# Two-layer graph-attention kernel: ordering of mask-buffer reuse on the vector engine in the first layer

A Trainium2 kernel in raw Bass, reviewed for correctness before it was run.

## The reference

~~~python
import numpy as np
import jax
import jax.numpy as jnp
def _softmax(x, axis=-1):
    return jax.nn.softmax(x, axis=axis)
def _gelu(x):
    return jax.nn.gelu(x, approximate=True)
def _silu(x):
    return jax.nn.silu(x)
def _sigmoid(x):
    return jax.nn.sigmoid(x)
def _layernorm(x, axis=-1, eps=1e-05):
    m = jnp.mean(x, axis=axis, keepdims=True)
    v = jnp.var(x, axis=axis, keepdims=True)
    return (x - m) / jnp.sqrt(v + eps)
def _scatter_add(tgt, idx, src, axis=0):
    return tgt.at[idx].add(src)
def _segment_sum(src, seg, n):
    return jax.ops.segment_sum(src, seg, n)
kernel_name = 'mk_adj_resnorm_d2_adj_r2_a4bab5'
def setup_inputs(seed: int=0):
    np.random.seed(seed)
    _w = jnp.asarray
    def _rec_inputs():
        import jax
        import jax.numpy as jnp
        _gk = jax.random.key(seed)
        x = -0.001003 + 1 * jax.random.normal(jax.random.fold_in(_gk, 1), (6144, 128), jnp.float32)
        _w = (1.0 + jnp.arange(6144, dtype=jnp.float32)) ** (-0.5)
        _w = _w / _w.mean()
        _pij = jnp.clip(0.000651042 * _w[:, None] * _w[None, :], 0.0, 1.0)
        _a = jax.random.uniform(jax.random.fold_in(_gk, 2), (6144, 6144)) < _pij
        adj = _a.astype(jnp.int32)
        return (x, adj)
    x, adj = _rec_inputs()
    def _L0_gnn_setup():
        import jax, jax.numpy as jnp
        import numpy as np
        M = 6144
        N = 6144
        D = 128
        TEMPERATURE = 0.07
        NEG_PAD = jnp.float32(-2 ** 32 + 1)
        key = jax.random.key(seed)
        k1, k2, k3, k4 = jax.random.split(key, 4)
        xx_anchor = jax.random.normal(k1, (M, D), dtype=jnp.float32)
        inp = jax.random.normal(k2, (N, D), dtype=jnp.float32)
        adj = (jax.random.uniform(k3, (M, N)) < 0.002).astype(jnp.int32)
        limit = jnp.sqrt(6.0 / (D + D)).astype(jnp.float32)
        weight = jax.random.uniform(k4, (D, D), minval=-limit, maxval=limit, dtype=jnp.float32)
        return {'xx_anchor': xx_anchor, 'input': inp, 'adj': adj, 'weight': weight}
    _L0_gnn_all = _L0_gnn_setup()
    _L0_gnn_in = {k: v for k, v in _L0_gnn_all.items() if k in ('input', 'weight')}
    del _L0_gnn_all
    def _L1_gnn_setup():
        import jax, jax.numpy as jnp
        import numpy as np
        N = 4096
        IN_F = 128
        OUT_F = 128
        ALPHA = 0.2
        NEG_INF = -9000000000000000.0
        key = jax.random.key(seed)
        k1, k2, k3, k4, k5 = jax.random.split(key, 5)
        mole_out = jax.random.normal(k1, (N, IN_F), dtype=jnp.float32)
        adj = jax.random.randint(k2, (N, N), 0, 2, dtype=jnp.int32)
        W = jax.random.normal(k3, (IN_F, OUT_F), dtype=jnp.float32) / np.sqrt(IN_F)
        a1 = jax.random.normal(k4, (OUT_F,), dtype=jnp.float32) / np.sqrt(2 * OUT_F)
        a2 = jax.random.normal(k5, (OUT_F,), dtype=jnp.float32) / np.sqrt(2 * OUT_F)
        return {'mole_out': mole_out, 'adj': adj, 'W': W, 'a1': a1, 'a2': a2}
    _L1_gnn_all = _L1_gnn_setup()
    _L1_gnn_in = {k: v for k, v in _L1_gnn_all.items() if k in ('W', 'a1', 'a2')}
    del _L1_gnn_all
    return {'x': x, 'adj': adj, 'L0_gnn_input': _L0_gnn_in['input'], 'L0_gnn_weight': _L0_gnn_in['weight'], 'L1_gnn_W': _L1_gnn_in['W'], 'L1_gnn_a1': _L1_gnn_in['a1'], 'L1_gnn_a2': _L1_gnn_in['a2']}
def reference(x, adj, L0_gnn_input, L0_gnn_weight, L1_gnn_W, L1_gnn_a1, L1_gnn_a2):
    import jax
    import jax.numpy as jnp
    def _L0_gnn_ref(xx_anchor, input, adj, weight):
        import jax, jax.numpy as jnp
        import numpy as np
        M = 6144
        N = 6144
        D = 128
        TEMPERATURE = 0.07
        NEG_PAD = jnp.float32(-2 ** 32 + 1)
        anchor_adj = jnp.einsum('md,de,ne->mn', xx_anchor, weight, input)
        scores = jnp.where(adj > 0, anchor_adj, NEG_PAD)
        atten = jax.nn.softmax(scores / TEMPERATURE, axis=1)
        return atten @ input
    def _L1_gnn_ref(mole_out, adj, W, a1, a2):
        import jax, jax.numpy as jnp
        import numpy as np
        N = 4096
        IN_F = 128
        OUT_F = 128
        ALPHA = 0.2
        NEG_INF = -9000000000000000.0
        Wh = mole_out @ W
        s1 = Wh @ a1
        s2 = Wh @ a2
        e = jax.nn.leaky_relu(s1[:, None] + s2[None, :], negative_slope=ALPHA)
        att = jnp.where(adj > 0, e, NEG_INF)
        att = jax.nn.softmax(att, axis=1)
        h_prime = att @ Wh
        return jax.nn.elu(h_prime)
    x = _layernorm(x + _L0_gnn_ref(x, L0_gnn_input, adj, L0_gnn_weight), axis=-1)
    x = _layernorm(x + _L1_gnn_ref(x, adj, L1_gnn_W, L1_gnn_a1, L1_gnn_a2), axis=-1)
    return x
_drawn_inputs = setup_inputs
def setup_inputs(seed=0):
    import zlib
    import numpy as np
    out = dict(_drawn_inputs(seed))
    spreads = {}
    factors = {}
    for name, (base, spread) in spreads.items():
        noise = np.random.default_rng([zlib.crc32(name.encode()), seed]).standard_normal(out[name].shape)
        drawn = base * np.exp(spread * noise) if base else spread * noise
        out[name] = jnp.asarray(drawn.astype(out[name].dtype))
    for name, factor in factors.items():
        out[name] = (out[name] * factor).astype(out[name].dtype)
    return out
~~~

## The kernel before

This version failed with a data race:

~~~text
RaceCondition: Single-core race (core 0)
WRITE(neg_mask) without proper synchronization with prior op READ(neg_mask) which is DVE instruction #41, but this WRITE is only synchronized with DVE instructions through #39.
Prior Instruction I-5059 : DVE TENSOR_TENSOR_REDUCE_ADD_MAX wait:S[scored]>=2 out=[dt.float32@rows_set+512:[[12336, 128], [1, 512]], dt.float32@part_max_set+1:[[12, 128], [1, 1]]] in=[dt.float32@ps_set+512:[[4096, 128], [1, 512]], dt.bfloat16@neg_mask_set+512:[[6144, 128], [1, 512]], -300000000000000000000000000000000000000, 1] isa_opcode=174 verify=True op_name=TENSOR_TENSOR_REDUCE_ADD_MAX rd1_en=True subdim=0 shape=CustomDveShape.TTSS imm2=0.0 row=1 perf_max=0 stateful=False 
Current Instruction I-5070 : DVE TensorScalarPtr wait:S[packed]>=3 out=[dt.bfloat16@neg_mask_set:[[6144, 128], [1, 1536]]] in=[dt.int32@adj_sb_set:[[6144, 128], [1, 1536]], 0, -1152921504606847000] op0=AluOpType.is_le reverse0=False op1=AluOpType.mult reverse1=False apply_transpose=False is_tensor_scalar_addr=False is_scalar_tensor_tensor=False is_tensor_tensor_scan=False negate_second_output=False  update:S[mask_set]++1
~~~

~~~python
import math
from contextlib import ExitStack
import concourse.bass as bass
from concourse import mybir
P = 128
CHUNK = 512
QUARTERS = 4
BITS = 16
LAG = 3
PT_SLOTS = 3
MASK_SLOTS = 4
TEMPERATURE = 0.07
SLOPE = 0.2
EPS = 1e-5
SPLIT_SCALE = 64.0
MASK_BIG = 2.0 ** 60
PROB_SHIFT = 14 * math.log(2.0)
ALU = mybir.AluOpType
ACT = mybir.ActivationFunctionType
AX_X = mybir.AxisListType.X
F32, F16, BF16 = mybir.dt.float32, mybir.dt.float16, mybir.dt.bfloat16
I32, U16 = mybir.dt.int32, mybir.dt.uint16
RMAX = bass.bass_isa.ReduceOp.max
def build(nc, x, adj, inp, w0, w1, a1, a2, out):
    N, D = x.shape
    NB = N // P
    C = N // CHUNK
    QW = N // QUARTERS
    QC = C // QUARTERS
    NBT = NB // BITS
    BPC = CHUNK // P
    NSB = 3 if C % 3 == 0 else 2
    P1_SLOTS = min(8, N // CHUNK)
    NG = N // CHUNK
    assert D == P and N % (BITS * P) == 0 and NB % 2 == 0 and NG % 2 == 0
    EXP_SCALE = 1.0 / (TEMPERATURE * SPLIT_SCALE * SPLIT_SCALE)
    with ExitStack() as ctx:
        def sb(name, shape, dt):
            return ctx.enter_context(nc.sbuf_tensor(name, shape, dt))
        def sem(name):
            return ctx.enter_context(nc.semaphore(name))
        ident = sb("ident", [P, P], F32)
        bit_weight = sb("bit_weight", [P, BITS, P], BF16)
        zT = sb("zT", [P, 2, N], F16)
        vals = sb("vals", [P, NB, 2 * P], F16)
        adj_sb = sb("adj_sb", [P, QUARTERS, QW], I32)
        neg_mask = sb("neg_mask", [P, QUARTERS, QW], BF16)
        rows = sb("rows", [P, 2 * N + NB], F32)
        pT_hi = sb("pT_hi", [P, PT_SLOTS, CHUNK], F16)
        pT_lo = sb("pT_lo", [P, PT_SLOTS, CHUNK], F16)
        adjT_bits = sb("adjT_bits", [P, NBT, N], U16)
        x1T = sb("x1T", [P, N], F32)
        w0_sb, w0T, w1_first, w1T = (x1T[:, i * P:(i + 1) * P] for i in range(4))
        a12 = sb("a12", [P, 2], F32)
        wa = sb("wa", [P, 2], F32)
        consts = sb("consts", [P, 8], F32)
        xq = sb("xq", [P, P], F32)
        xr = sb("xr", [P, 2, P], F32)
        xT_hi = sb("xT_hi", [P, 2, P], F16)
        xT_lo = sb("xT_lo", [P, 2, P], F16)
        part_max = sb("part_max", [P, C], F32)
        row_max = sb("row_max", [P, 1], F32)
        exp_bias = sb("exp_bias", [P, 2], F32)
        part_sum = sb("part_sum", [P, 2, QUARTERS], F32)
        small = sb("small", [P, 8], F32)
        att = sb("att", [P, 2 * P], F32)
        stats = sb("stats", [P, 6], F32)
        moments = sb("moments", [P, 2], F32)
        s_top = sb("s_top", [P, 2], F32)
        mean_x1 = sb("mean_x1", [P, 2], F32)
        ps = ctx.enter_context(nc.psum_tensor("ps", [P, 8, CHUNK], F32))
        SCORE0, PT0, PV, PACK, MISC = 0, 3, 5, 6, 7
        def scores_bank(c):
            return ps[:, SCORE0 + c % NSB, :]
        def row_chunk(par, c, w=CHUNK):
            return rows[:, par * N + c * w:par * N + (c + 1) * w]
        after_bits = bit_weight[:].bitcast(F32).rearrange("p g w -> p (g w)")
        s2 = after_bits[:, 0:4 * NB].rearrange("p (s b) -> p s b", s=4)
        mean_rep, mean_wh = after_bits[:, 4 * NB:4 * NB + P], after_bits[:, 4 * NB + P:4 * NB + 2 * P]
        at_f = 4 * NB + 2 * P
        w1_sb, wa1_rep = after_bits[:, at_f:at_f + P], after_bits[:, at_f + P:at_f + 2 * P]
        at_f += 2 * P
        den = after_bits[:, at_f:at_f + 4 * BPC].rearrange("p (s k) -> p s k", k=BPC)
        stats4 = after_bits[:, at_f + 16:at_f + 16 + 6 * BPC].rearrange("p (k s) -> p k s", s=6)
        moments4 = after_bits[:, at_f + 40:at_f + 40 + 2 * BPC].rearrange("p (k s) -> p k s", s=2)
        ve4, rstd4 = after_bits[:, at_f + 48:at_f + 52], after_bits[:, at_f + 52:at_f + 56]
        x1_stage = pT_hi[:].bitcast(F32).rearrange("p s w -> p (s w)")[:, 0:CHUNK]
        r_all = rows[:, 0:N]
        vals1 = rows[:, N:N + NB * (P + 1)].rearrange("p (b d) -> p b d", d=P + 1)
        p1 = adj_sb[:].bitcast(F32).rearrange("p q w -> p (q w)")
        masks = neg_mask[:].bitcast(U16).rearrange("p q w -> p (q w)")
        work = zT[:].bitcast(F32).rearrange("p q w -> p (q w)")
        def p1_slot(n):
            s = n % P1_SLOTS
            return p1[:, s * CHUNK:(s + 1) * CHUNK]
        def mask_slot(bit):
            s = bit % MASK_SLOTS
            return masks[:, s * NBT * CHUNK:(s + 1) * NBT * CHUNK].rearrange("p (b w) -> p b w", w=CHUNK)
        def work_buf(i):
            return work[:, i * CHUNK:(i + 1) * CHUNK].rearrange("p (k d) -> p k d", d=P)
        h1_w, h_w, hx_w, x1r_w = work_buf(0), work_buf(1), work_buf(2), work_buf(3)
        y_w = vals[:].bitcast(F32).rearrange("p b w -> p (b w)")[:, 0:2 * CHUNK].rearrange("p (s k d) -> p s k d", s=2, d=P)
        ex_w = vals[:].bitcast(F32).rearrange("p b w -> p (b w)")[:, 2 * CHUNK:3 * CHUNK].rearrange("p (k d) -> p k d", d=P)
        v_w = vals[:].bitcast(F32).rearrange("p b w -> p (b w)")[:, 3 * CHUNK:4 * CHUNK].rearrange("p (k d) -> p k d", d=P)
        weights_in = sem("weights_in")
        w1_in = sem("w1_in")
        inp_in = sem("inp_in")
        adj_in = [sem(f"adj_in{q}") for q in range(QUARTERS)]
        xq_in = sem("xq_in")
        xr_in = [sem(f"xr_in{i}") for i in range(2)]
        const_set = sem("const_set")
        ident_set = sem("ident_set")
        bitw_set = sem("bitw_set")
        wT_turned = sem("wT_turned")
        wT_copied = sem("wT_copied")
        wa_made = sem("wa_made")
        wa_copied = sem("wa_copied")
        wa1_spread = sem("wa1_spread")
        inp_turned = sem("inp_turned")
        inpT_copied = sem("inpT_copied")
        z_made = sem("z_made")
        z_hi = sem("z_hi")
        z_lo = sem("z_lo")
        vals_hi = sem("vals_hi")
        vals_lo = sem("vals_lo")
        x_turned, xT_hi_set, xT_lo_set = sem("x_turned"), sem("xT_hi_set"), sem("xT_lo_set")
        att_out = sem("att_out")
        max_set, bias_set = sem("max_set"), sem("bias_set")
        sum_set, inv_set, scaled_set = sem("sum_set"), sem("inv_set"), sem("scaled_set")
        u1_set, u_set, stats_set, moments_set = sem("u1_set"), sem("u_set"), sem("stats_set"), sem("moments_set")
        ve_set, rstd_set, x1_set = sem("ve_set"), sem("rstd_set"), sem("x1_set")
        x1_turned, x1T_set = sem("x1_turned"), sem("x1T_set")
        mask_set = sem("mask_set")
        exp_set = sem("exp_set")
        scored, masked = sem("scored"), sem("masked")
        turned, pT_hi_set, pT_lo_set, pv_done = sem("turned"), sem("pT_hi_set"), sem("pT_lo_set"), sem("pv_done")
        packed, bits_set = sem("packed"), sem("bits_set")
        s2_made, s2_copied, s_part, s_all = sem("s2_made"), sem("s2_copied"), sem("s_part"), sem("s_all")
        s2_shifted, e_set, d_set, d_col = sem("s2_shifted"), sem("e_set"), sem("d_set"), sem("d_col")
        s1_made, s1_clamped, r_set = sem("s1_made"), sem("s1_clamped"), sem("r_set")
        wh_made, vals1_set = sem("wh_made"), sem("vals1_set")
        mean_sum, mean_scaled, mean_repd, mean_made, mean_set = (
            sem("mean_sum"), sem("mean_scaled"), sem("mean_repd"), sem("mean_made"), sem("mean_set"))
        bits_open, p1_set, p1_used = sem("bits_open"), sem("p1_set"), sem("p1_used")
        x1_staged, acc_done = sem("x1_staged"), sem("acc_done")
        empty_set, den_set, inv1_set = sem("empty_set"), sem("den_set"), sem("inv1_set")
        h1_set, h_set, hneg_set, hx_set, ex_set = (
            sem("h1_set"), sem("h_set"), sem("hneg_set"), sem("hx_set"), sem("ex_set"))
        elu_set, v_set, stats4_set, moments4_set = sem("elu_set"), sem("v_set"), sem("stats4_set"), sem("moments4_set")
        ve4_set, rstd4_set, y_set, y_out = sem("ve4_set"), sem("rstd4_set"), sem("y_set"), sem("y_out")
        def after(eng, s, count):
            if not isinstance(count, int) or count > 0:
                eng.wait_ge(s, count)
        def alone(eng, s, count):
            if not isinstance(count, int):
                eng.to_reg(count)
            eng.wait_ge(ident_set, 1)
            eng.wait_ge(s, count)
        def at(k):
            return min(k, C - 1)
        def turn_of(t, c):
            return (1, c - LAG) if c >= LAG else (2, C - LAG + c)
        def tiles(eng, body):
            for t in (0, 1):
                body(t, t % 2, t)
            with eng.Fori(0, (NB - 4) // 2) as pair:
                for par in range(2):
                    body(2 * pair + 2 + par, par, None)
            for t in (NB - 2, NB - 1, NB, NB + 1):
                body(t, t % 2, t)
        def scores_of(known):
            return known is None or known < NB
        def turn_at(known, c):
            if known is None:
                return True
            off, _ = turn_of(known, c)
            return 0 <= known - off < NB
        def ends_tile(known):
            return known is None or known >= 2
        def groups(eng, body):
            for g in (0, 1, 2):
                body(g, g % 2, g)
            if NG > 4:
                with eng.Fori(0, (NG - 4) // 2) as pair:
                    for i in range(2):
                        body(2 * pair + 3 + i, (1 + i) % 2, None)
            for g in (NG - 1, NG):
                body(g, g % 2, g)
        block = ctx.enter_context(nc.Block())
        @block.sync
        def _(sp):
            inp_rows = inp.rearrange("(b p) d -> p b d", p=P)
            sp.dma_start(w0_sb, w0).then_inc(weights_in, 16)
            for q in range(QUARTERS):
                b = NB // QUARTERS
                dst = rows[:, q * b * P:(q + 1) * b * P].rearrange("p (b d) -> p b d", d=P)
                sp.dma_start(dst, inp_rows[:, q * b:(q + 1) * b, :]).then_inc(inp_in, 16)
            sp.dma_start(w1_first, w1).then_inc(weights_in, 16)
            sp.dma_start(a12[:, 0:1], a1.rearrange("(d a) -> d a", a=1)).then_inc(weights_in, 16)
            sp.dma_start(a12[:, 1:2], a2.rearrange("(d a) -> d a", a=1)).then_inc(weights_in, 16)
            def load_tile(t, par, known):
                if scores_of(known):
                    after(sp, x_turned, t)
                    sp.dma_start(xq[:], x[bass.ds(t * P, P), :]).then_inc(xq_in, 16)
                    for q in range(QUARTERS):
                        after(sp, mask_set, QUARTERS * (t - 1) + q + 1 if known != 0 else 0)
                        sp.dma_start(adj_sb[:, q, :], adj[bass.ds(t * P, P), q * QW:(q + 1) * QW]).then_inc(adj_in[q], 16)
                if known is None or 1 <= known <= NB:
                    after(sp, x1_turned, t - 2)
                    sp.dma_start(xr[:, 1 - par, :], x[bass.ds((t - 1) * P, P), :]).then_inc(xr_in[1 - par], 16)
            tiles(sp, load_tile)
            sp.wait_ge(packed, C * NB)
            sp.dma_start(w1_sb, w1).then_inc(w1_in, 16)
            def store_group(g, par, known):
                if known != 0:
                    after(sp, y_set, g)
                    sp.dma_start(out[bass.ds((g - 1) * CHUNK, CHUNK), :].rearrange("(k p) d -> p k d", p=P),
                                 y_w[:, 1 - par]).then_inc(y_out, 16)
            groups(sp, store_group)
            sp.wait_ge(y_out, 16 * NG)
        @block.gpsimd
        def _(pool):
            nc.gpsimd.memset(ident[:], 0.0).then_inc(const_set, 1)
            nc.gpsimd.memset(consts[:, 0:1], 65535.0).then_inc(const_set, 1)
            nc.gpsimd.memset(consts[:, 4:8], -0.5).then_inc(const_set, 1)
            pool.wait_ge(const_set, 3)
            nc.gpsimd.affine_select(out=ident[:], in_=ident[:], compare_op=ALU.not_equal, fill=1.0, base=0,
                                    pattern=[[-1, P]], channel_multiplier=1).then_inc(ident_set, 1)
            def tile_rstd(t, par, known):
                if ends_tile(known):
                    pool.wait_ge(ve_set, t - 1)
                    nc.gpsimd.tensor_tensor(small[:, 4:5], small[:, 3:4], consts[:, 4:5], ALU.pow).then_inc(rstd_set, 1)
            tiles(pool, tile_rstd)
            pool.wait_ge(s_part, 1)
            nc.gpsimd.partition_all_reduce(s_top[:, 1:2], s_top[:, 0:1], P, RMAX).then_inc(s_all, 1)
            def group_side(g, par, known):
                if known is None or known < NG:
                    if known is None or known > 0:
                        pool.wait_ge(acc_done, g)
                    pool.wait_ge(x1T_set, NB)
                    nc.gpsimd.tensor_copy(x1_stage, x1T[:, bass.ds(g * CHUNK, CHUNK)]).then_inc(x1_staged, 1)
                if known != 0:
                    if known is None or known >= 2:
                        alone(pool, ex_set, g - 1)
                    alone(pool, h_set, g)
                    nc.gpsimd.tensor_scalar(h1_w, h_w, 0.0, None, ALU.min).then_inc(hneg_set, 1)
                    nc.gpsimd.tensor_scalar(hx_w, h_w, 0.0, -1.0, ALU.max, ALU.add).then_inc(hx_set, 1)
                    pool.wait_ge(ex_set, g)
                    pool.wait_ge(hx_set, g)
                    nc.gpsimd.tensor_tensor(ex_w, hx_w, ex_w, ALU.add).then_inc(elu_set, 1)
                    pool.wait_ge(elu_set, g)
                    if known is None or known >= 2:
                        pool.wait_ge(y_set, g - 1)
                    nc.gpsimd.tensor_tensor(v_w, ex_w, x1r_w, ALU.add).then_inc(v_set, 1)
                    pool.wait_ge(ve4_set, g)
                    nc.gpsimd.tensor_tensor(rstd4, ve4, consts[:, 4:4 + BPC], ALU.pow).then_inc(rstd4_set, 1)
            groups(pool, group_side)
        @block.tensor
        def _(pe):
            pe.wait_ge(ident_set, 1)
            pe.wait_ge(weights_in, 64)
            nc.tensor.transpose(ps[:, MISC, 0:P], w0_sb, ident[:])
            nc.tensor.transpose(ps[:, MISC, P:2 * P], w1_first, ident[:]).then_inc(wT_turned, 1)
            pe.wait_ge(wT_copied, 1)
            nc.tensor.matmul(ps[:, PACK, 0:2], w1T, a12[:], start=True, stop=True).then_inc(wa_made, 1)
            def turn_inp(c):
                pe.wait_ge(inp_in, 16 * QUARTERS)
                after(pe, inpT_copied, c - 1)
                for b in range(BPC):
                    mm = nc.tensor.transpose(ps[:, c % 2, b * P:(b + 1) * P],
                                             rows[:, (c * BPC + b) * P:(c * BPC + b + 1) * P], ident[:])
                mm.then_inc(inp_turned, 1)
            turn_inp(0)
            for c in range(C):
                if c + 1 < C:
                    turn_inp(c + 1)
                pe.wait_ge(inpT_copied, c + 1)
                after(pe, z_lo, c - 1)
                nc.tensor.matmul(ps[:, 2 + c % 2, :], w0T, row_chunk(1, c), start=True, stop=True).then_inc(z_made, 1)
            def turn_x(t, par):
                pe.wait_ge(xq_in, 16 * (t + 1))
                after(pe, x1T_set, t - 3)
                nc.tensor.transpose(ps[:, MISC, 0:P], xq[:], ident[:]).then_inc(x_turned, 1)
            turn_x(0, 0)
            pe.wait_ge(z_lo, C)
            pe.wait_ge(vals_lo, QUARTERS)
            pe.wait_ge(bitw_set, BITS)
            pe.wait_ge(wa_copied, 1)
            def attend(t_of, bc):
                n = C * t_of + bc
                pe.wait_ge(pT_lo_set, n + 1)
                if bc == 0:
                    after(pe, att_out, t_of)
                acc = ps[:, PV, 0:2 * P]
                s = bc % PT_SLOTS
                for b in range(BPC):
                    jb = bc * BPC + b
                    cols = slice(b * P, (b + 1) * P)
                    nc.tensor.matmul(acc, pT_hi[:, s, cols], vals[:, jb, :], start=(jb == 0), stop=False,
                                     skip_group_check=True)
                    mm = nc.tensor.matmul(acc[:, P:2 * P], pT_lo[:, s, cols], vals[:, jb, 0:P], start=False,
                                          stop=(jb == NB - 1), skip_group_check=True)
                mm.then_inc(pv_done, 1)
            def tile_steps(t, par, known):
                for c in range(C):
                    if turn_at(known, c):
                        off, bc = turn_of(t, c)
                        pb = par if off == 2 else 1 - par
                        n = C * (t - off) + bc
                        pe.wait_ge(exp_set, QUARTERS * (t - off) + bc // QC + 1)
                        after(pe, pT_lo_set, n - 1)
                        for b in range(BPC):
                            mm = nc.tensor.transpose(ps[:, PT0 + bc % 2, b * P:(b + 1) * P],
                                                     rows[:, pb * N + bc * CHUNK + b * P:pb * N + bc * CHUNK + (b + 1) * P],
                                                     ident[:])
                        mm.then_inc(turned, 1)
                    if scores_of(known):
                        if c == 0:
                            pe.wait_ge(xT_lo_set, t + 1)
                        after(pe, masked, C * t + c + 1 - NSB)
                        cols = slice(c * CHUNK, (c + 1) * CHUNK)
                        nc.tensor.matmul(scores_bank(c), xT_hi[:, par, :], zT[:, 0, cols], start=True, stop=False)
                        nc.tensor.matmul(scores_bank(c), xT_hi[:, par, :], zT[:, 1, cols], start=False, stop=False)
                        nc.tensor.matmul(scores_bank(c), xT_lo[:, par, :], zT[:, 0, cols], start=False,
                                         stop=True).then_inc(scored, 1)
                    if c == 0:
                        if known is None or turn_at(known - 1, C - 1) and known >= 1:
                            off, bc = turn_of(t, C - 1)
                            attend(t - off - 1, bc)
                    elif turn_at(known, c - 1):
                        off, bc = turn_of(t, c - 1)
                        attend(t - off, bc)
                    if scores_of(known):
                        pe.wait_ge(mask_set, QUARTERS * t + c // QC + 1)
                        for jb in range(c * BPC, (c + 1) * BPC):
                            bt, g = jb // BITS, jb % BITS
                            if jb == 0:
                                after(pe, bits_set, t)
                            w = jb * P - (c // QC) * QW
                            mm = nc.tensor.matmul(ps[:, PACK, bt * P:(bt + 1) * P], neg_mask[:, c // QC, w:w + P],
                                                  bit_weight[:, g, :], start=(g == 0), stop=(g == BITS - 1))
                        mm.then_inc(packed, 1)
                    if c == at(5) and (known is None or known < NB - 1):
                        turn_x(t + 1, 1 - par)
                    if c == at(11) and ends_tile(known):
                        pe.wait_ge(x1_set, t - 1)
                        pe.wait_ge(xT_lo_set, t + 2 if known is None else min(known + 2, NB))
                        nc.tensor.transpose(ps[:, MISC, P:2 * P], xr[:, par, :], ident[:]).then_inc(x1_turned, 1)
            tiles(pe, tile_steps)
            pe.wait_ge(x1T_set, NB)
            for jb in range(NB):
                mm = nc.tensor.matmul(ps[:, 0, jb:jb + 1], x1T[:, jb * P:(jb + 1) * P], wa[:, 1:2], start=True, stop=True)
            mm.then_inc(s2_made, 1)
            pe.wait_ge(s_all, 1)
            pe.wait_ge(wa1_spread, 1)
            pe.wait_ge(w1_in, 16)
            for c in range(C):
                after(pe, s1_clamped, c - 1)
                nc.tensor.matmul(ps[:, 1 + c % 2, :], wa1_rep, x1T[:, c * CHUNK:(c + 1) * CHUNK],
                                 start=True, stop=True).then_inc(s1_made, 1)
            for jb in range(NB):
                after(pe, vals1_set, jb - 3)
                nc.tensor.matmul(ps[:, 4 + jb % 4, 0:P], x1T[:, jb * P:(jb + 1) * P], w1_sb,
                                 start=True, stop=True).then_inc(wh_made, 1)
            pe.wait_ge(mean_repd, 1)
            nc.tensor.matmul(ps[:, 3, 0:P], mean_rep, w1_sb, start=True, stop=True).then_inc(mean_made, 1)
            pe.wait_ge(mean_set, 1)
            pe.wait_ge(vals1_set, NB)
            pe.wait_ge(d_col, 1)
            def group_products(g, par, known):
                if known is not None and known >= NG:
                    return
                after(pe, h1_set, g - 1)
                for n in range(NB):
                    bit, bt = n // NBT, n % NBT
                    pe.wait_ge(p1_set, NB * g + n + 1)
                    for k in range(BPC):
                        mm = nc.tensor.matmul(ps[:, 4 * par + k, 0:P + 1], p1_slot(n)[:, k * P:(k + 1) * P],
                                              vals1[:, bt * BITS + bit, :], start=(n == 0), stop=(n == NB - 1))
                    mm.then_inc(p1_used, 1)
                pe.wait_ge(x1_staged, g + 1)
                for k in range(BPC):
                    mm = nc.tensor.transpose(ps[:, 4 * par + k, 2 * P:3 * P], x1_stage[:, k * P:(k + 1) * P], ident[:])
                mm.then_inc(acc_done, 1)
            groups(pe, group_products)
        @block.scalar
        def _(act):
            act.wait_ge(wT_turned, 1)
            nc.scalar.copy(w0T, ps[:, MISC, 0:P])
            nc.scalar.copy(w1T, ps[:, MISC, P:2 * P]).then_inc(wT_copied, 1)
            inp_v = rows[:, 0:N].rearrange("p (b d) -> p b d", d=P)
            for c in range(C):
                act.wait_ge(inp_turned, c + 1)
                nc.scalar.copy(row_chunk(1, c), ps[:, c % 2, :]).then_inc(inpT_copied, 1)
                act.wait_ge(z_made, c + 1)
                nc.scalar.activation(zT[:, 0, c * CHUNK:(c + 1) * CHUNK], ps[:, 2 + c % 2, :], ACT.Copy,
                                     scale=SPLIT_SCALE).then_inc(z_hi, 1)
                if c % QC == 0:
                    b = slice(c // QC * (NB // QUARTERS), (c // QC + 1) * (NB // QUARTERS))
                    nc.scalar.activation(vals[:, b, 0:P], inp_v[:, b, :], ACT.Copy, scale=SPLIT_SCALE).then_inc(vals_hi, 1)
            def xT_high(t, par):
                act.wait_ge(x_turned, t + 1)
                nc.scalar.activation(xT_hi[:, par, :], ps[:, MISC, 0:P], ACT.Copy, scale=SPLIT_SCALE).then_inc(xT_hi_set, 1)
            xT_high(0, 0)
            def bits_out(t):
                act.wait_ge(packed, C * (t + 1))
                nc.scalar.activation(adjT_bits[:, :, bass.ds(t * P, P)],
                                     ps[:, PACK, 0:NBT * P].rearrange("p (b w) -> p b w", w=P), ACT.Identity,
                                     bias=consts[:, 0:1], scale=-1.0).then_inc(bits_set, 1)
            def tile_steps(t, par, known):
                for c in range(C):
                    if c == 0 and (known is None or 1 <= known <= NB):
                        bits_out(t - 1)
                    if turn_at(known, c):
                        off, bc = turn_of(t, c)
                        n = C * (t - off) + bc
                        act.wait_ge(turned, n + 1)
                        after(act, pv_done, n + 1 - PT_SLOTS)
                        nc.scalar.copy(pT_hi[:, bc % PT_SLOTS, :], ps[:, PT0 + bc % 2, :]).then_inc(pT_hi_set, 1)
                    if c % QC == 0 and (known is None or 1 <= known <= NB):
                        q = c // QC
                        act.wait_ge(bias_set, t)
                        if known is None or known >= 3:
                            act.wait_ge(sum_set, t - 2)
                        nc.scalar.activation(row_chunk(1 - par, q, QW), row_chunk(1 - par, q, QW), ACT.Exp,
                                             bias=exp_bias[:, 1 - par:2 - par], scale=EXP_SCALE,
                                             accum_out=part_sum[:, 1 - par, q:q + 1]).then_inc(exp_set, 1)
                    if c == at(5) and (known is None or known < NB - 1):
                        xT_high(t + 1, 1 - par)
                    if c == at(11) and ends_tile(known):
                        act.wait_ge(x1_turned, t - 1)
                        nc.scalar.copy(x1T[:, bass.ds((t - 2) * P, P)], ps[:, MISC, P:2 * P]).then_inc(x1T_set, 1)
            tiles(act, tile_steps)
            act.wait_ge(s2_shifted, 1)
            nc.scalar.activation(s2[:, 2, :], s2[:, 1, :], ACT.Exp, scale=1.0 - SLOPE).then_inc(e_set, 1)
            nc.scalar.activation(s2[:, 3, :], s2[:, 1, :], ACT.Exp, scale=SLOPE).then_inc(d_set, 1)
            act.wait_ge(d_set, 1)
            for c in range(C):
                act.wait_ge(s1_clamped, c + 1)
                nc.scalar.activation(r_all[:, c * CHUNK:(c + 1) * CHUNK], r_all[:, c * CHUNK:(c + 1) * CHUNK], ACT.Exp,
                                     scale=-(1.0 - SLOPE)).then_inc(r_set, 1)
            for jb in range(NB):
                act.wait_ge(wh_made, jb + 1)
                nc.scalar.activation(vals1[:, jb, 0:P], ps[:, 4 + jb % 4, 0:P], ACT.Copy,
                                     scale=s2[:, 3, jb:jb + 1]).then_inc(vals1_set, 1)
            def group_end(g, par, known):
                if known == 0:
                    return
                act.wait_ge(acc_done, g)
                act.wait_ge(inv1_set, g)
                if known is None or known >= 2:
                    act.wait_ge(v_set, g - 1)
                for k in range(BPC):
                    nc.scalar.activation(h1_w[:, k, :], ps[:, 4 * (1 - par) + k, 0:P], ACT.Copy, scale=den[:, 2, k:k + 1])
                nc.scalar.copy(x1r_w, ps[:, 4 * (1 - par):4 * (1 - par) + BPC, 2 * P:3 * P]).then_inc(h1_set, 1)
                act.wait_ge(hneg_set, g)
                nc.scalar.activation(ex_w, h1_w, ACT.Exp).then_inc(ex_set, 1)
            groups(act, group_end)
        @block.vector
        def _(dve):
            dve.wait_ge(ident_set, 1)
            for g in range(BITS):
                nc.vector.tensor_scalar(bit_weight[:, g, :], ident[:], -(2.0 ** g) / MASK_BIG, None,
                                        ALU.mult).then_inc(bitw_set, 1)
            dve.wait_ge(wa_made, 1)
            nc.vector.tensor_copy(wa[:], ps[:, PACK, 0:2]).then_inc(wa_copied, 1)
            inp_v = rows[:, 0:N].rearrange("p (b d) -> p b d", d=P)
            for c in range(C):
                dve.wait_ge(z_hi, c + 1)
                cols = slice(c * CHUNK, (c + 1) * CHUNK)
                nc.vector.scalar_tensor_tensor(out=zT[:, 1, cols], in0=ps[:, 2 + c % 2, :], scalar=SPLIT_SCALE,
                                               in1=zT[:, 0, cols], op0=ALU.mult, op1=ALU.subtract).then_inc(z_lo, 1)
                if c % QC == 0:
                    b = slice(c // QC * (NB // QUARTERS), (c // QC + 1) * (NB // QUARTERS))
                    dve.wait_ge(vals_hi, c // QC + 1)
                    nc.vector.scalar_tensor_tensor(out=vals[:, b, P:2 * P], in0=inp_v[:, b, :], scalar=SPLIT_SCALE,
                                                   in1=vals[:, b, 0:P], op0=ALU.mult, op1=ALU.subtract).then_inc(vals_lo, 1)
            def xT_low(t, par):
                dve.wait_ge(xT_hi_set, t + 1)
                nc.vector.scalar_tensor_tensor(out=xT_lo[:, par, :], in0=ps[:, MISC, 0:P], scalar=SPLIT_SCALE,
                                               in1=xT_hi[:, par, :], op0=ALU.mult, op1=ALU.subtract).then_inc(xT_lo_set, 1)
            def make_mask(t, q, known):
                dve.wait_ge(adj_in[q], 16 * (t + 1))
                after(dve, packed, C * (t - 1) + (q + 1) * QC if known != 0 else 0)
                nc.vector.tensor_scalar(neg_mask[:, q, :], adj_sb[:, q, :], 0.0, -MASK_BIG, ALU.is_le,
                                        ALU.mult).then_inc(mask_set, 1)
            xT_low(0, 0)
            dve.wait_ge(vals_lo, QUARTERS)
            for q in range(QUARTERS - 1):
                make_mask(0, q, 0)
            def tile_steps(t, par, known):
                for c in range(C):
                    if c == LAG + 1 and ends_tile(known):
                        dve.wait_ge(pv_done, C * (t - 1))
                        after(dve, u_set, t - 2)
                        nc.vector.tensor_copy(att[:], ps[:, PV, 0:2 * P]).then_inc(att_out, 1)
                    if scores_of(known):
                        dve.wait_ge(mask_set, QUARTERS * t + c // QC + 1)
                        after(dve, turned, C * (t - 2) + c + 1 if known is None or known >= 2 else 0)
                        w = (c % QC) * CHUNK
                        if c == 0:
                            after(dve, max_set, t)
                        alone(dve, scored, C * t + c + 1)
                        nc.vector.tensor_tensor_reduce(row_chunk(par, c), scores_bank(c),
                                                       neg_mask[:, c // QC, w:w + CHUNK], 1.0, -3.0e38, ALU.add,
                                                       ALU.max, part_max[:, c:c + 1]).then_inc(masked, 1)
                    if turn_at(known, c):
                        off, bc = turn_of(t, c)
                        n = C * (t - off) + bc
                        dve.wait_ge(pT_hi_set, n + 1)
                        s = bc % PT_SLOTS
                        nc.vector.tensor_tensor(pT_lo[:, s, :], ps[:, PT0 + bc % 2, :], pT_hi[:, s, :],
                                                ALU.subtract).then_inc(pT_lo_set, 1)
                    if c % QC == 0:
                        if c == 0 and scores_of(known):
                            make_mask(t, QUARTERS - 1, known)
                        elif c > 0 and (known is None or known < NB - 1):
                            make_mask(t + 1, c // QC - 1, None)
                    if c == at(5) and (known is None or known < NB - 1):
                        xT_low(t + 1, 1 - par)
                    if ends_tile(known):
                        if c == at(4):
                            nc.vector.reduce_sum(small[:, 0:1], part_sum[:, par, :], AX_X).then_inc(sum_set, 1)
                            dve.wait_ge(sum_set, t - 1)
                            nc.vector.reciprocal(small[:, 1:2], small[:, 0:1]).then_inc(inv_set, 1)
                        if c == at(5):
                            dve.wait_ge(inv_set, t - 1)
                            nc.vector.tensor_scalar(small[:, 2:3], small[:, 1:2], 1.0 / SPLIT_SCALE, None,
                                                    ALU.mult).then_inc(scaled_set, 1)
                        if c == at(6):
                            dve.wait_ge(scaled_set, t - 1)
                            dve.wait_ge(att_out, t - 1)
                            dve.wait_ge(xr_in[par], 16 * (t // 2) if isinstance(t, int) else 8 * (t - par))
                            nc.vector.scalar_tensor_tensor(out=xr[:, par, :], in0=att[:, 0:P], scalar=small[:, 2:3],
                                                           in1=xr[:, par, :], op0=ALU.mult, op1=ALU.add).then_inc(u1_set, 1)
                        if c == at(7):
                            dve.wait_ge(u1_set, t - 1)
                            nc.vector.scalar_tensor_tensor(out=xr[:, par, :], in0=att[:, P:2 * P], scalar=small[:, 2:3],
                                                           in1=xr[:, par, :], op0=ALU.mult, op1=ALU.add).then_inc(u_set, 1)
                        if c == at(8):
                            dve.wait_ge(u_set, t - 1)
                            nc.vector.bn_stats(stats[:], xr[:, par, :]).then_inc(stats_set, 1)
                            alone(dve, stats_set, t - 1)
                            nc.vector.bn_aggr(moments[:], stats[:]).then_inc(moments_set, 1)
                        if c == at(9):
                            dve.wait_ge(moments_set, t - 1)
                            nc.vector.tensor_scalar(small[:, 3:4], moments[:, 1:2], EPS, None, ALU.add).then_inc(ve_set, 1)
                        if c == at(10):
                            dve.wait_ge(rstd_set, t - 1)
                            nc.vector.tensor_scalar(xr[:, par, :], xr[:, par, :], moments[:, 0:1], small[:, 4:5], ALU.subtract,
                                                    ALU.mult).then_inc(x1_set, 1)
                    if c == C - 1 and scores_of(known):
                        dve.wait_ge(masked, C * (t + 1))
                        nc.vector.reduce_max(row_max[:], part_max[:], AX_X).then_inc(max_set, 1)
                        dve.wait_ge(max_set, t + 1)
                        after(dve, exp_set, QUARTERS * (t - 1) if known is None or known >= 2 else 0)
                        nc.vector.tensor_scalar(exp_bias[:, par:par + 1], row_max[:], -EXP_SCALE, PROB_SHIFT, ALU.mult,
                                                ALU.add).then_inc(bias_set, 1)
            tiles(dve, tile_steps)
            dve.wait_ge(packed, C * NB)
            dve.wait_ge(wa_copied, 1)
            nc.vector.tensor_scalar(wa1_rep, ident[:], 0.0, wa[:, 0:1], ALU.mult, ALU.add).then_inc(wa1_spread, 1)
            dve.wait_ge(s2_made, 1)
            nc.vector.tensor_copy(s2[:, 0, :], ps[:, 0, 0:NB]).then_inc(s2_copied, 1)
            dve.wait_ge(s2_copied, 1)
            nc.vector.reduce_max(s_top[:, 0:1], s2[:, 0, :], AX_X).then_inc(s_part, 1)
            dve.wait_ge(s_all, 1)
            nc.vector.tensor_scalar(s2[:, 1, :], s2[:, 0, :], s_top[:, 1:2], None, ALU.subtract).then_inc(s2_shifted, 1)
            for c in range(C):
                dve.wait_ge(s1_made, c + 1)
                nc.vector.tensor_scalar(r_all[:, c * CHUNK:(c + 1) * CHUNK], ps[:, 1 + c % 2, :], s_top[:, 1:2], 0.0,
                                        ALU.add, ALU.max).then_inc(s1_clamped, 1)
            dve.wait_ge(x1T_set, NB)
            nc.vector.reduce_sum(mean_x1[:, 0:1], x1T[:], AX_X).then_inc(mean_sum, 1)
            dve.wait_ge(mean_sum, 1)
            nc.vector.tensor_scalar(mean_x1[:, 1:2], mean_x1[:, 0:1], 1.0 / N, None, ALU.mult).then_inc(mean_scaled, 1)
            dve.wait_ge(mean_scaled, 1)
            nc.vector.tensor_scalar(mean_rep, ident[:], 0.0, mean_x1[:, 1:2], ALU.mult, ALU.add).then_inc(mean_repd, 1)
            dve.wait_ge(d_set, 1)
            nc.vector.tensor_copy(vals1[:, :, P:P + 1], s2[:, 3, :].rearrange("p (b a) -> p b a", a=1)).then_inc(d_col, 1)
            dve.wait_ge(mean_made, 1)
            nc.vector.tensor_copy(mean_wh, ps[:, 3, 0:P]).then_inc(mean_set, 1)
            dve.wait_ge(mean_set, 1)
            dve.wait_ge(r_set, C)
            dve.wait_ge(packed, C * NB)
            dve.wait_ge(bits_set, NB)
            def open_bits(g, bit):
                nc.vector.tensor_scalar(mask_slot(bit), adjT_bits[:, :, bass.ds(g * CHUNK, CHUNK)], bit, 1,
                                        ALU.logical_shift_right, ALU.bitwise_and).then_inc(bits_open, 1)
            def group_end(g, par, known, n):
                banks = slice(4 * (1 - par), 4 * (1 - par) + BPC)
                if n == 1:
                    dve.wait_ge(acc_done, g)
                    col = ps[:, banks, P:P + 1]
                    e3 = den[:, 0, :].rearrange("p (k a) -> p k a", a=1)
                    nc.vector.tensor_scalar(e3, col, 0.0, None, ALU.is_equal).then_inc(empty_set, 1)
                    dve.wait_ge(empty_set, g)
                    nc.vector.tensor_tensor(den[:, 1, :].rearrange("p (k a) -> p k a", a=1), col, e3,
                                            ALU.add).then_inc(den_set, 1)
                if n == 2:
                    dve.wait_ge(den_set, g)
                    nc.vector.reciprocal(den[:, 2, :], den[:, 1, :]).then_inc(inv1_set, 1)
                if n == 5:
                    dve.wait_ge(h1_set, g)
                    if known is None or known >= 2:
                        dve.wait_ge(hx_set, g - 1)
                    for k in range(BPC):
                        op = nc.vector.scalar_tensor_tensor(out=h_w[:, k, :], in0=mean_wh, scalar=den[:, 0, k:k + 1],
                                                            in1=h1_w[:, k, :], op0=ALU.mult, op1=ALU.add)
                    op.then_inc(h_set, 1)
                if n == 11:
                    dve.wait_ge(v_set, g)
                    for k in range(BPC):
                        op = nc.vector.bn_stats(stats4[:, k, :], v_w[:, k, :])
                    op.then_inc(stats4_set, 1)
                if n == 12:
                    alone(dve, stats4_set, g)
                    for k in range(BPC):
                        op = nc.vector.bn_aggr(moments4[:, k, :], stats4[:, k, :])
                    op.then_inc(moments4_set, 1)
                if n == 13:
                    dve.wait_ge(moments4_set, g)
                    nc.vector.tensor_scalar(ve4.rearrange("p (k a) -> p k a", a=1), moments4[:, :, 1:2], EPS, None,
                                            ALU.add).then_inc(ve4_set, 1)
                if n == 15:
                    dve.wait_ge(rstd4_set, g)
                    if known is None or known >= 3:
                        dve.wait_ge(y_out, 16 * (g - 2))
                    for k in range(BPC):
                        op = nc.vector.tensor_scalar(y_w[:, 1 - par, k, :], v_w[:, k, :], moments4[:, k, 0:1],
                                                     rstd4[:, k:k + 1], ALU.subtract, ALU.mult)
                    op.then_inc(y_set, 1)
            def group_weights(g, par, known):
                active = known is None or known < NG
                if active:
                    open_bits(g, 0)
                for n in range(NB):
                    bit, bt = n // NBT, n % NBT
                    if active:
                        if bt == 0 and bit + 1 < BITS:
                            open_bits(g, bit + 1)
                        dve.wait_ge(bits_open, BITS * g + bit + 1)
                        after(dve, p1_used, NB * g + n + 1 - P1_SLOTS)
                        jb = bt * BITS + bit
                        nc.vector.scalar_tensor_tensor(out=p1_slot(n), in0=r_all[:, bass.ds(g * CHUNK, CHUNK)],
                                                       scalar=s2[:, 2, jb:jb + 1], in1=mask_slot(bit)[:, bt, :],
                                                       op0=ALU.max, op1=ALU.mult).then_inc(p1_set, 1)
                    if known != 0:
                        group_end(g, par, known, n)
            groups(dve, group_weights)
def kernel(x, adj, L0_gnn_input, L0_gnn_weight, L1_gnn_W, L1_gnn_a1, L1_gnn_a2):
    import numpy as np
    import concourse.bacc as bacc
    from concourse.bass_utils import run_bass_kernel_spmd
    nc = bacc.Bacc("TRN2", target_bir_lowering=False, num_devices=1)
    given = {"x": x, "adj": adj, "inp": L0_gnn_input, "w0": L0_gnn_weight, "w1": L1_gnn_W, "a1": L1_gnn_a1,
             "a2": L1_gnn_a2}
    arrays = {name: np.ascontiguousarray(a) for name, a in given.items()}
    aps = [nc.dram_tensor(name, a.shape, mybir.dt.from_np(a.dtype), kind="ExternalInput").ap()
           for name, a in arrays.items()]
    out = nc.dram_tensor("out", arrays["x"].shape, F32, kind="ExternalOutput").ap()
    build(nc, *aps, out)
    result = run_bass_kernel_spmd(nc, [arrays], core_ids=[0])
    return result.results[0]["out"]
~~~

## The change

The kernel computes two residual graph-attention layers over a 6144-node adjacency. The first layer streams 48 row tiles through a software pipeline, and the second works in 12 column groups from a bit-packed transposed adjacency. `neg_mask` is built per quarter by the vector engine, added to the scores by `tensor_tensor_reduce`, and also packed into bits by the tensor engine. The change makes `make_mask` wait on `masked` as well as `packed`, so a quarter is rewritten only after the vector engine's own reads and the tensor engine's reads of the previous tile have completed.

~~~diff
--- before.py
+++ after.py
@@ -480,8 +480,9 @@
                 nc.vector.scalar_tensor_tensor(out=xT_lo[:, par, :], in0=ps[:, MISC, 0:P], scalar=SPLIT_SCALE,
                                                in1=xT_hi[:, par, :], op0=ALU.mult, op1=ALU.subtract).then_inc(xT_lo_set, 1)
             def make_mask(t, q, known):
                 dve.wait_ge(adj_in[q], 16 * (t + 1))
+                after(dve, masked, C * (t - 1) + (q + 1) * QC if known != 0 else 0)
                 after(dve, packed, C * (t - 1) + (q + 1) * QC if known != 0 else 0)
                 nc.vector.tensor_scalar(neg_mask[:, q, :], adj_sb[:, q, :], 0.0, -MASK_BIG, ALU.is_le,
                                         ALU.mult).then_inc(mask_set, 1)
             xT_low(0, 0)
~~~

## The check

The check is the build for the chip, then a run in the instruction-level simulator with its race detector on. The run must end, and the outputs must be finite and agree with the reference within bounds. The ways it can end:

A. it passes
B. a data race: two accesses to the same memory (SBUF, PSUM or DRAM) that nothing orders, a PSUM bank conflict among them
C. a semaphore race: a wait that different increments can meet, or an increment or clear that is not ordered with a wait and can change what the wait sees
D. deadlock or hang: instructions wait on each other for ever, whether the build finds the cycle, the simulator stops, or the run times out
E. NaN or inf turns up in an output or on the way
F. wrong values: finite, but they differ from the reference by more than the check allows
G. a read of memory that was never written or still holds another tile's data, or an access out of bounds
H. the build refuses the kernel: no space, an operand or instruction that the hardware rules do not allow, or a check of the builder such as low-precision accumulation
I. the chip stops the program with an error

## The review, before the run

Numbers used: NB=48, C=12, QC=3, NSB=3, NBT=3, NG=12.

**The changed wait.** In tile t at c=3(q+1), `make_mask(t + 1, c // QC - 1, None)` waits for `masked` ≥ 12t+c. That is chunk c-1, the last reader of quarter q. Chunk c's reduce has already been issued, but it reads quarter q+1.

At c=0, `make_mask(t, QUARTERS - 1, known)` waits for 12t, which is every reduce of the previous tile. Tile 0 passes `known == 0` and skips the wait.

The old report fits this. Chunk 3's `scored` wait proves only `masked` ≥ 1, so chunk 1's read was still open. With `masked` ≥ 3, chunks 0 to 2 are complete.

The increments waited for always precede the wait in the vector queue, so the wait cannot block for ever. `masked` has a single in-order producer. `packed` still covers the tensor engine's reads of the same quarter.

**Other first-layer vector hazards.**
- `part_max`: `after(dve, max_set, t)` precedes chunk 0.
- `rows`: `turned` ≥ 12(t-2)+c+1 covers the transpose of the old chunk, and that transpose waited for `exp_set`.
- `att`, `small`, `stats`, `moments`, `xr`: each step waits on its predecessor's semaphore. Those self-waits also cover tiles 48 and 49, where no `tensor_tensor_reduce` runs.
- `exp_bias`: guarded by `exp_set` ≥ 4(t-1).
- `part_sum`: guarded by `sum_set` ≥ t-2.

**PSUM.**
- Score banks rotate by three against `masked`.
- PT banks wait for `pT_lo_set` ≥ n-1, after both readers.
- PV waits for `att_out`, and PACK waits for `bits_set`.
- MISC is held by `xT_lo_set` before the x1 transpose and by `x1T_set` before `turn_x`.
- Phase two inherits order through `x1T_set` = 48, `mean_set` and `vals1_set`.

**Pipeline progress.** The attend of tile t-2's chunk 11 runs in tensor step 3. The vector copy at step 4 waits for `pv_done` = 12(t-1). The tensor engine's step-4 attend then waits for `att_out` = t-1. No cycle forms. The `adj_in[q]`, `xq_in` and `xr_in[i]` semaphores each have one transfer in flight, while `weights_in` and `inp_in` are waited at their totals.

**Mask slots in layer two.** At n=3b, `open_bits(g, b+1)` overwrites bit b-3, last read at n-7. The preceding `bits_open` wait proves that the opening of bit b-1 is complete. That opening was issued just after n-7, so the margin is exact but sufficient. The group boundary also holds: bits 12 and 13 end at n=41, which the wait for bit 15 proves.

**p1 and accumulators.** Eight slots divide 48, and `p1_used` guards reuse. Group banks alternate and wait for `h1_set` ≥ g-1, which follows `inv1_set` and therefore the denominator reads.

**Numerics.** Empty rows hold exactly -2^60, and the bias cancels it to 0, giving uniform weights. The largest probability is 2^14, which fits fp16. The packed sum is at most 65535 and exact. The clamp in `r_all` only rescales a row. The `is_equal` term supplies the mean for empty rows in layer two.

**Space and uninitialised reads.** SBUF use is about 206.5 KiB per partition and is unchanged. `vals1` gets its 129th column from `d_col`, and no unwritten reads were found. Three register waits before one instruction already occur at the c=6 residual step.

**Least trusted place.** `dve.wait_ge(y_out, 16 * (g - 2))` can run with stores g-2 and g-1 both issued on one semaphore. "DMA: Bandwidth & Descriptors" in the Trainium skill says such a count may be met by the later transfer. At g=3 the wait is 16 while 32 may arrive.

A strict check on semaphore increments could object there. Both stores use one queue and are issued about one 48-step group apart, so the simulated values should be right. This store path is untouched by the edit.

Chances: A 0.62, B 0.12, C 0.12, D 0.03, E 0.03, F 0.04, G 0.01, H 0.02, I 0.01.

Forecast: A.

## The result

The version failed with a semaphore race.

~~~text
SemaphoreRace: DVE (I-6679) waits for semaphore $191 y_out >= 16, which can be met by SP (I-214) (incremented it to 16) and also by SP (I-216) (incremented it to 32): on hardware the wait may pass after either.
~~~

## The repair

A later version passed the same check. Against the failing version:

~~~diff
--- before.py
+++ after.py
@@ -147,7 +147,7 @@
         h1_set, h_set, hneg_set, hx_set, ex_set = (
             sem("h1_set"), sem("h_set"), sem("hneg_set"), sem("hx_set"), sem("ex_set"))
         elu_set, v_set, stats4_set, moments4_set = sem("elu_set"), sem("v_set"), sem("stats4_set"), sem("moments4_set")
-        ve4_set, rstd4_set, y_set, y_out = sem("ve4_set"), sem("rstd4_set"), sem("y_set"), sem("y_out")
+        ve4_set, rstd4_set, y_set, y_out = sem("ve4_set"), sem("rstd4_set"), sem("y_set"), [sem(f"y_out{i}") for i in range(2)]
         def after(eng, s, count):
             if not isinstance(count, int) or count > 0:
                 eng.wait_ge(s, count)
@@ -215,9 +215,10 @@
                 if known != 0:
                     after(sp, y_set, g)
                     sp.dma_start(out[bass.ds((g - 1) * CHUNK, CHUNK), :].rearrange("(k p) d -> p k d", p=P),
-                                 y_w[:, 1 - par]).then_inc(y_out, 16)
+                                 y_w[:, 1 - par]).then_inc(y_out[1 - par], 16)
             groups(sp, store_group)
-            sp.wait_ge(y_out, 16 * NG)
+            for i in range(2):
+                sp.wait_ge(y_out[i], 16 * NG // 2)
         @block.gpsimd
         def _(pool):
             nc.gpsimd.memset(ident[:], 0.0).then_inc(const_set, 1)
@@ -626,7 +627,7 @@
                 if n == 15:
                     dve.wait_ge(rstd4_set, g)
                     if known is None or known >= 3:
-                        dve.wait_ge(y_out, 16 * (g - 2))
+                        dve.wait_ge(y_out[1 - par], 8 * (g - 4 + par) + 16)
                     for k in range(BPC):
                         op = nc.vector.tensor_scalar(y_w[:, 1 - par, k, :], v_w[:, k, :], moments4[:, k, 0:1],
                                                      rstd4[:, k:k + 1], ALU.subtract, ALU.mult)
~~~

## Why

**The fault.** Every output store signals one semaphore. In `store_group` the sync engine waits only for `after(sp, y_set, g)`, then issues a store that ends in `.then_inc(y_out, 16)`. It never waits for the store before it.

The vector engine reuses the two halves of `y_w` and guards that with `dve.wait_ge(y_out, 16 * (g - 2))`. The threshold is meant to say that store g-2 has finished. It says so only if no later store can add to the count before store g-2 has finished.

**Counting it out.** N=6144 gives NG=12. `groups` runs g = 0, 1, 2, then 3 to 10 in the loop, then 11 and 12.
- `store_group` does nothing at g=0, so the first increment of `y_out` (to 16) is the store at g=1 and the second (to 32) is the store at g=2. These are I-214 and I-216.
- The condition `known is None or known >= 3` skips the wait for g=1 and g=2. The first wait is at g=3 with threshold 16*(3-2) = 16, which is the reported one.
- At g=1 `par` is 1, so the store reads `y_w[:, 0]`. At g=2 it reads `y_w[:, 1]`. At g=3 the vector engine writes `y_w[:, 0]` again, so it needs the g=1 store complete.

By that wait the vector engine has already issued its g=2 writes with `y_set`, the second increment, so the sync engine is free to issue the g=2 store. No wait orders its increments after those of the g=1 store. Increments of either store can bring `y_out` to 16, which is what the message says. The same pattern holds for every later g: stores g-2 and g-1 can both be outstanding.

**Relation to the edit.** The added `masked` wait in `make_mask` has nothing to do with this. The earlier version stopped on `neg_mask` in the first layer, and the store path belongs to the second. This run gave no `neg_mask` report, and the repaired version keeps the line and passes, so the edit did its own job and uncovered an older fault.

**The repair.** `y_out` becomes two semaphores, one per half of `y_w`. The store increments `y_out[1 - par]`, the index of the half it reads, and the vector engine waits on that same index.

The new threshold is `8 * (g - 4 + par) + 16`:
- g=3: 16, one store on index 0.
- g=4: 16, one store on index 1.
- g=5: 32, stores 1 and 3.
- g=11 and g=12: 80, five stores each.

When group g waits, only store g-2 can still be open on that semaphore. Store g-4 was waited for by group g-2, and store g needs `y_set` ≥ g, which comes after this wait. Each threshold therefore has one meaning, so this is a cure and not a silencing of the check.

The final wait on each semaphore for `16 * NG // 2` = 96 (six stores) follows from the split. The old final wait for the total of all stores was not ambiguous.

**Not settled.** The run does not show what values the failing version would have produced. A single semaphore with the threshold raised to `16 * (g - 1)` would also be unambiguous, at the cost of waiting for the newer store (not run).

## On a chip

It could do harm: "DMA: Bandwidth & Descriptors" in the Trainium skill states that a store runs on up to 16 engines that finish independently, and that with two transfers on one semaphore the later one's early completions can fill the count for the earlier one. The vector engine could then overwrite half of `y_w` while an older store still reads it, giving wrong output rows with no error. By the code the two stores are issued about one 48-step group apart, so it would need one engine to lag far behind; no chip run is shown.

## The review in hindsight

The review found the exact line, the exact trip and the exact numbers: "At g=3 the wait is 16 while 32 may arrive." It even cited the rule that makes the count ambiguous, then forecast A and gave C only 0.12.

The step that went wrong is: "Both stores use one queue and are issued about one 48-step group apart, so the simulated values should be right." That answers whether the values come out right, which is a different question from whether different increments can meet the wait, the very definition of C. It also leans on queue order and timing. The page the review cited says completion is not FIFO per issuing engine, and no line of `store_group` waits for the previous store.

The closing remark, "This store path is untouched by the edit," carried weight it could not bear. The earlier run had stopped in the first layer, so the second layer's semaphores had not been cleared by any run shown. The review had applied the right test elsewhere, passing `adj_in[q]` for "one transfer in flight" and `inp_in` as "waited at their totals". `y_out` fails both tests, and that was readable from the code.

## What to carry to other kernels

For each semaphore that transfers increment, count how many can be outstanding before a wait on it passes. A threshold below the total that may have been issued by the time the wait passes can be ambiguous as soon as two can be in flight together, however far apart they were issued. Give each reused buffer slot its own semaphore and recount the thresholds per slot. When a fix lets a run get further, read the later phases as code that has never been checked, even though the edit does not touch them.
